# A change to a kernel

A Trainium2 kernel in raw Bass for eight cores. Each change is traced through the code before it is run; then its result is given, and at the end why.

## The inputs

The reference program's inputs, by name, type and shape, before any split over the cores:

~~~text
x: float32 [4, 512, 512]
ctx_1024: float32 [4, 512, 256]
L0_xattn_in_proj_w: float32 [512, 256]
L0_xattn_conv_w: float32 [512, 4]
L0_xattn_conv_b: float32 [512]
L0_xattn_x_proj_w: float32 [48, 512]
L0_xattn_dt_proj_w: float32 [512, 16]
L0_xattn_dt_proj_b: float32 [512]
L0_xattn_A_log: float32 [512, 16]
L0_xattn_D: float32 [512]
L0_ffn_lut: float32 [16]
L0_ffn_gate_idx: int32 [1376, 512]
L0_ffn_up_idx: int32 [1376, 512]
L0_ffn_down_idx: int32 [512, 1376]
~~~

## The kernel

This version passes the check below. Parts that the changes do not touch are left out, as marked.

~~~python
from contextlib import ExitStack
import concourse.bass as bass
import concourse.mybir as mybir
ALU = mybir.AluOpType
ACT = mybir.ActivationFunctionType
AX = mybir.AxisListType
F32 = mybir.dt.float32
F16 = mybir.dt.float16
I32 = mybir.dt.int32
I16 = mybir.dt.int16
P = 128
EPS = 1e-5
INTER = 1376
CORES = 8
def mamba_ffn(nc, ctx_t, x_gate, x_own, win_t, conv_w, conv_b, xproj_t, dt_t, dt_b, a_log, d_skip, lut_rep, shape_c,
              idx_gu, idx_dn, out):
    DM, L = ctx_t.shape
    DI = win_t.shape[1]
    DS = a_log.shape[1]
    DR = dt_t.shape[0]
    KC = conv_w.shape[1]
    NX = xproj_t.shape[1]
    TO, HID = x_own.shape
    ET, KM, TT, ST = DI // P, DM // P, TO // P, HID // P
    OWN = L - TO
    NLUT = 16
    NPAIR = NLUT // 2
    HALF = P // 2
    KG = HID // HALF
    JT = -(-INTER // P)
    NH = 2 * JT
    GRP = 2
    NGRP = DS // GRP
    SLOTS = 3
    ACT_LESS = (2,)
    FAR, EVEN = 2, 6
    LAG = 3
    HSLOTS = 4
    RING = 3
    DVE_OUT = (4, 8, 10, 14, 15)
    POOL_OUT = tuple(n for n in range(DS) if n not in DVE_OUT)
    ACT_AFF = 5
    PLANES = NLUT // 2
    def rows(j):
        return min(P, INTER - j * P)
    def gu_col(s):
        return sum(KG * rows(t // 2) for t in range(s))
    def units(s):
        w = KG * rows(s // 2)
        return [(c, min(512, w - c)) for c in range(0, w, 512)]
    def unit_no(s):
        return sum(len(units(t)) for t in range(s))
    b_d = nc.dram_tensor("b_scratch", [DS, L], F32, kind="Internal").ap()
    ctx = ExitStack()
    with ctx:
        def sem(name):
            return ctx.enter_context(nc.semaphore(name))
        def sb(name, shape, dt=F32, stack=ctx):
            return stack.enter_context(nc.sbuf_tensor(name, shape, dt))
        bank = [ctx.enter_context(nc.psum_tensor(f"bank{i}", [P, 512], F32)) for i in range(8)]
        w_gu = sb("w_gu", [P, 2 * KG * INTER], F16)
        idx_d = sb("idx_d", [P, JT, HID], I16)
        delta = sb("delta", [P, ET, L])
        du = sb("du", [P, ET, L])
        x1 = sb("x1", [P, TT, HID])
        gz = sb("gz", [P, TT, DI])
        acc_d = sb("acc_d", [P, TT, DI])
# ... lines 68 to 82 left out
        lut_lo = sb("lut_lo", [P, NPAIR])
        table = sb("table", [P, PLANES, P], F16)
        lut_i = sb("lut_i", [P, 2], I32)
        sc = sb("sc", [P, 8])
        out_scale, tanh_scale = sc[:, 0:1], sc[:, 1:2]
        half = sb("half", [P, ST])
        neg_ident = sb("neg_ident", [P, P], F16)
# ... lines 90 to 94 left out
        nsc = sb("nsc", [P, 4, TT])
        zn = x1[:].rearrange("p a (b t) -> p (a b) t", t=TO)
        z_tanh = acc_p[:].rearrange("p a (b t) -> p (a b) t", t=TO)
        with ExitStack() as before:
            ctx_sb = sb("ctx_sb", [P, KM, L], stack=before)
            win_sb = sb("win_sb", [P, KM, DI], stack=before)
            xpad = sb("xpad", [P, ET, L + KC - 1], stack=before)
            conv_diag = sb("conv_diag", [P, 2, KC, P], stack=before)
            warm = sb("warm", [P, 512], F16, stack=before)
            d_diag = sb("d_diag", [P, ET, P], stack=before)
            u_sb = sb("u_sb", [P, ET, L], stack=before)
            v_half = sb("v_half", [P, ET, L], stack=before)
            v_tanh = sb("v_tanh", [P, ET, L], stack=before)
            xg_sb = sb("xg_sb", [P, ST, HID], stack=before)
            xproj_sb = sb("xproj_sb", [P, ET, NX], stack=before)
            dt_sb = sb("dt_sb", [DR, DI], stack=before)
            xdbl = sb("xdbl", [NX, L], stack=before)
        with ExitStack() as scanning:
            dec = sb("dec", [P, SLOTS, ET, L], stack=scanning)
            h = sb("h", [P, HSLOTS, ET, L], stack=scanning)
            b_rows = sb("b_rows", [P, 2, GRP, L], stack=scanning)
            y_part = sb("y_part", [P, 2, TT, DI], stack=scanning)
        wd_hi = sb("wd_hi", [P, JT, HID], F16)
        wd_lo = sb("wd_lo", [P, JT, HID], F16)
        sb("gap", [P, SLOTS * ET * L - JT * HID])
        pair = sb("pair", [P, 2, NPAIR, HID])
        bit0 = sb("bit0", [P, 2, HID], I16)
        bits = sb("bits", [P, 3, HID], I16)
        sb("rest", [P, 2 * GRP * L + 2 * TT * DI - 5 * HID // 2])
        with ExitStack() as decoding:
            plane = sb("plane", [P, 2, PLANES, KG * P], F16, stack=decoding)
            idx_in = sb("idx_in", [P, 2, KG * P], I32, stack=decoding)
            idx_s = sb("idx_s", [P, 2, KG * P], I16, stack=decoding)
        xn = sb("xn", [P, TT, KG, 2, HALF])
        xt_hi = sb("xt_hi", [P, KG, TO], F16)
        xt_lo = sb("xt_lo", [P, KG, TO], F16)
        g_tanh = sb("g_tanh", [P, RING, TO])
        u_gate = sb("u_gate", [P, RING, TO])
        q_gate = sb("q_gate", [P, RING, TO])
        h_hi = sb("h_hi", [P, JT, TO], F16)
        sb("under_planes", [P, PLANES * KG * P - TT * HID * 2 - KG * TO - 3 * RING * TO - JT * TO // 2])
        out_sb = sb("out_sb", [P, TT, HID])
        h_lo = sb("h_lo", [P, JT, TO], F16)
        names = """warm_ready ctx_loaded win_loaded cw_loaded vec_loaded consts_loaded lut_loaded xg_loaded proj_loaded
            x_loaded
            idxd_loaded half_ready pad_zero setup_act diag_ready lut_step table_ready xp_ready xpad_ready v_ready
            vh_ready u_ready xdbl_ready xdbl_copied dt_ready abs_ready relu_ready exp_ready w_ready t_ready ln_ready
            lnt_ready delta_ready du_ready ctt_ready ct_ready ud_ready ud_copied zstat zpow zn_ready ztanh_ready
            gz_ready gzt_ready gz_copied b_stored idx_cast planes_ready unit_ready unit_copied db_done dec_done scan_done
            ht_ready yp_ready accp_done accd_done yz_done x1_ready fin_stat npow xn_ready xnt_ready xhi_ready
            xsub_ready xlo_ready negi_ready
            bit0_ready masks_ready pairs_act pairs_pool picked level wdhi_ready wdlo_ready gu_ready us_ready q_ready
            hs_ready hhi_ready hlo_ready dn_ready out_ready out_stored""".split()
        S = {name: sem(name) for name in names}
        idx_loaded = [sem(f"idx_loaded{i}") for i in range(2)]
        conv_step = [sem(f"conv_step{i}") for i in range(2)]
        b_loaded = [sem(f"b_loaded{i}") for i in range(2)]
        block = ctx.enter_context(nc.Block())
        DEC_BANK = (0, 1, 2)
        CONV_BANK = (7, 3, 4, 5)
        CONV_PE = 2
        XP_ORDER = (2, 3, 0, 1)
        U_ORDER = (0, 2, 3, 1)
        WARM = 14
        GU_BANK = (7, 0, 1, 2)
        OUT_BANK = (3, 4)
        GATE_AT = (4, 6)
        EARLY = {"softplus": 0, "skip": 2}
        IN_SCAN = 4
        SCAN_STEPS = [min(NH, IN_SCAN + (n * (NH - IN_SCAN)) // (DS - 1)) for n in range(DS + 1)]
        assert SCAN_STEPS[DS] == NH
        def early(place):
            order = list(EARLY)
            nxt = order.index(place) + 1
            return range(EARLY[place], EARLY[order[nxt]] if nxt < len(order) else IN_SCAN)
        def act_lines(j):
            return ACT_AFF - (j in ACT_LESS)
        def act_before(j):
            return sum(act_lines(i) for i in range(j))
        def gates_at(j):
            return [i for i in range(JT) if min(i + (i < EVEN) + (i < FAR), JT - 2) == j]
        def turn_bank(n, tt):
            return bank[3 + 2 * (n % 2) + tt]
        @block.sync
        def _(sp):
            def load_idx(s):
                if s >= 2:
                    sp.wait_ge(S["idx_cast"], s - 1)
                w = KG * rows(s // 2)
                sp.dma_start(idx_in[:, s % 2, 0:w], idx_gu[:, gu_col(s):gu_col(s) + w]).then_inc(idx_loaded[s % 2], 16)
            sp.dma_start(ctx_sb[:], ctx_t.rearrange("(k p) l -> p k l", p=P)).then_inc(S["ctx_loaded"], 16)
            sp.dma_start(win_sb[:], win_t.rearrange("(k p) e -> p k e", p=P)).then_inc(S["win_loaded"], 16)
            sp.dma_start(xg_sb[:], x_gate.rearrange("(s p) h -> p s h", p=P)).then_inc(S["xg_loaded"], 16)
            sp.dma_start(xproj_sb[:], xproj_t.rearrange("(t p) k -> p t k", p=P)).then_inc(S["proj_loaded"], 16)
            sp.dma_start(dt_sb[:], dt_t).then_inc(S["proj_loaded"], 16)
            load_idx(0)
            load_idx(1)
            load_idx(2)
            load_idx(3)
            sp.wait_ge(S["xdbl_copied"], 1)
            sp.dma_start(b_d, xdbl[DR:DR + DS, :]).then_inc(S["b_stored"], 16)
            sp.wait_ge(S["b_stored"], 16)
            sp.wait_ge(S["u_ready"], ET)
            sp.wait_ge(S["zn_ready"], ST)
            sp.wait_ge(S["ctt_ready"], 1)
            for g in range(NGRP):
                if g >= 2:
                    for s in range(SCAN_STEPS[(g - 2) * GRP], SCAN_STEPS[(g - 1) * GRP]):
                        if s + 2 < NH:
                            load_idx(s + 2)
                    sp.wait_ge(S["db_done"], (g - 1) * GRP)
                sp.dma_start(b_rows[:, g % 2], b_d[g * GRP:(g + 1) * GRP, :].partition_broadcast(P))\
                    .then_inc(b_loaded[g % 2], 16)
                if g == 1:
                    for s in range(4, IN_SCAN + 2):
                        load_idx(s)
            for s in range(SCAN_STEPS[DS - 2 * GRP], NH - 2):
                load_idx(s + 2)
            sp.wait_ge(S["idx_cast"], NH)
            sp.dma_start(out_sb[:], x_own.rearrange("(c p) h -> p c h", p=P)).then_inc(S["x_loaded"], 16)
            for tt in range(TT):
                sp.wait_ge(S["out_ready"], tt + 1)
                sp.dma_start(out[tt * P:(tt + 1) * P, :], out_sb[:, tt, :]).then_inc(S["out_stored"], 16)
            sp.wait_ge(S["out_stored"], TT * 16)
        @block.gpsimd
        def _(pool):
# ... lines 221 to 231 left out
            for st in range(ST):
                pool.tensor_scalar(zn[:, st, :], xg_sb[:, st, 0:TO], zsc[:, 1, st:st + 1], zsc[:, 3, st:st + 1],
                                   ALU.add, ALU.mult).then_inc(S["zn_ready"], 1)
            pool.dma_start(idx_d[:], idx_dn.rearrange("p (j h) -> p j h", j=JT)).then_inc(S["idxd_loaded"], 16)
            def state(n):
                if n == 0:
                    pool.wait_ge(S["du_ready"], 2 * ET)
                    pool.wait_ge(S["ud_ready"], TT)
                g = n // GRP
                if n % GRP == 0:
                    pool.wait_ge(b_loaded[g % 2], 16 * (g // 2 + 1))
                if n >= HSLOTS:
                    pool.wait_ge(S["ht_ready"], (n - HSLOTS + 1) * TT)
                pool.tensor_tensor(h[:, n % HSLOTS], du[:],
                                   b_rows[:, g % 2, n % GRP:n % GRP + 1, :].to_broadcast([P, ET, L]),
                                   ALU.mult).then_inc(S["db_done"], 1)
            def add_up(n):
                k = POOL_OUT.index(n)
                pool.wait_ge(S["yp_ready"], (k + 1) * TT)
                if k == 1:
                    pool.tensor_tensor(acc_p[:], y_part[:, 0], y_part[:, 1], ALU.add).then_inc(S["accp_done"], 1)
                elif k > 1:
                    pool.wait_ge(S["accp_done"], k - 1)
                    pool.tensor_tensor(acc_p[:], acc_p[:], y_part[:, k % 2], ALU.add).then_inc(S["accp_done"], 1)
            for n in range(DS):
                state(n)
                if n >= LAG and n - LAG in POOL_OUT:
                    add_up(n - LAG)
            for n in range(DS - LAG, DS):
                if n in POOL_OUT:
                    add_up(n)
            def lines(j):
                pool.wait_ge(S["bit0_ready"], j + 1)
                if j < 2:
                    pool.wait_ge(S["ht_ready"], (DS - 2 + 2 * j) * TT)
                if j >= 2:
                    pool.wait_ge(S["level"], j - 1)
                for k in range(act_lines(j), NPAIR):
                    pool.tensor_scalar(pair[:, j % 2, k, :], bit0[:, j % 2, :], lut_d[:, k:k + 1],
                                       lut_all[:, 2 * k:2 * k + 1], ALU.mult, ALU.add).then_inc(S["pairs_pool"], 1)
            def low_down(j):
                pool.wait_ge(S["wdhi_ready"], j + 1)
                pool.tensor_tensor(wd_lo[:, j, :], pair[:, j % 2, 0, :], wd_hi[:, j, :], ALU.subtract)\
                    .then_inc(S["wdlo_ready"], 1)
            def gated(j):
                r = rows(j)
                pool.wait_ge(S["q_ready"], j + 1)
                pool.wait_ge(S["us_ready"], j + 1)
                pool.tensor_tensor(q_gate[0:r, j % RING, :], q_gate[0:r, j % RING, :], u_gate[0:r, j % RING, :],
                                   ALU.mult).then_inc(S["hs_ready"], 1)
            def low_h(j):
                r = rows(j)
                pool.wait_ge(S["hhi_ready"], j + 1)
                pool.tensor_tensor(h_lo[0:r, j, :], q_gate[0:r, j % RING, :], h_hi[0:r, j, :], ALU.subtract)\
                    .then_inc(S["hlo_ready"], 1)
            pool.wait_ge(S["accp_done"], len(POOL_OUT) - 1)
            pool.wait_ge(S["gz_copied"], TT)
            pool.wait_ge(S["x_loaded"], 16)
            for tt in range(TT):
                pool.tensor_tensor(acc_p[:, tt], acc_p[:, tt], gz[:, tt], ALU.mult).then_inc(S["yz_done"], 1)
                pool.wait_ge(S["yz_done"], 2 * tt + 1)
                pool.tensor_tensor(acc_p[:, tt], acc_p[:, tt], out_sb[:, tt], ALU.add).then_inc(S["yz_done"], 1)
            lines(0)
            pool.wait_ge(S["fin_stat"], 4)
            pool.tensor_tensor(nsc[:, 2, :], nsc[:, 0, :], half[:, 0:TT], ALU.pow).then_inc(S["npow"], 1)
            pool.wait_ge(S["npow"], 1)
            pool.tensor_scalar(nsc[:, 3, :], nsc[:, 2, :], 256.0, 1.0, ALU.mult, ALU.mult).then_inc(S["npow"], 1)
            lines(1)
            lines(2)
            for j in range(JT - 1):
                low_down(j)
                for i in gates_at(j - 1):
                    low_h(i)
                for i in gates_at(j):
                    gated(i)
                if 1 <= j < JT - 2:
                    lines(j + 2)
            low_h(JT - 2)
            low_h(JT - 1)
        @block.scalar
        def _(act):
            act.dma_start(cw[:], conv_w.rearrange("(t p) k -> p t k", p=P)).then_inc(S["cw_loaded"], 16)
            act.dma_start(consts[:], shape_c).then_inc(S["consts_loaded"], 16)
            act.dma_start(lut_in[:], lut_rep).then_inc(S["lut_loaded"], 16)
            with nc.allow_non_contiguous_dma(reason="512 numbers each"):
                for i, v in enumerate((conv_b, dt_b, d_skip)):
                    act.dma_start(vec[:, i, :], v.rearrange("(t p) -> p t", p=P)).then_inc(S["vec_loaded"], 16)
            act.dma_start(neg_a[:], a_log.rearrange("(t p) n -> p t n", p=P)).then_inc(S["vec_loaded"], 16)
            def copy_units(s):
                for i, (c, w) in enumerate(units(s)):
                    k = unit_no(s) + i
                    act.wait_ge(S["unit_ready"], k + 1)
                    act.copy(w_gu[:, gu_col(s) + c:gu_col(s) + c + w], bank[DEC_BANK[k % 3]][:, 0:w])\
                        .then_inc(S["unit_copied"], 1)
            def cast(s):
                act.wait_ge(idx_loaded[s % 2], 16 * (s // 2 + 1))
                if s >= 2:
                    act.wait_ge(S["planes_ready"], (s - 1) * PLANES)
                w = KG * rows(s // 2)
                act.activation(idx_s[:, s % 2, 0:w], idx_in[:, s % 2, 0:w], ACT.Identity, bias=below)\
                    .then_inc(S["idx_cast"], 1)
            def decay(n):
                if n == 0:
                    act.wait_ge(S["v_ready"], CONV_PE)
                    act.wait_ge(S["ud_ready"], TT)
                if n >= SLOTS:
                    act.wait_ge(S["scan_done"], (n - SLOTS + 1) * ET)
                for et in range(ET):
                    if n == 0:
                        act.wait_ge(S["delta_ready"], et + 1)
                    act.activation(dec[:, n % SLOTS, et, :], delta[:, et, :], ACT.Exp,
                                   scale=neg_a[:, et, n:n + 1]).then_inc(S["dec_done"], 1)
            for i, et in enumerate(XP_ORDER):
                act.wait_ge(S["xp_ready"], i + 1)
                act.copy(xpad[:, et, KC - 1:], bank[3 + et][:]).then_inc(S["xpad_ready"], 1)
            act.wait_ge(S["consts_loaded"], 16)
            cast(0)
# ... lines 349 to 354 left out
            for et in U_ORDER:
                if et < CONV_PE:
                    act.wait_ge(S["v_ready"], et + 1)
                    v = bank[CONV_BANK[et]][:]
                else:
                    act.wait_ge(conv_step[et - CONV_PE], KC)
                    v = delta[:, et, :]
                act.activation(v_half[:, et, :], v, ACT.Identity, scale=0.5, bias=cb_half[:, et:et + 1])\
                    .then_inc(S["vh_ready"], 1)
                act.activation(v_tanh[:, et, :], v, ACT.Tanh, scale=0.5, bias=cb_half[:, et:et + 1])\
                    .then_inc(S["vh_ready"], 1)
            act.wait_ge(S["xdbl_ready"], 1)
            act.copy(xdbl[:], bank[6][0:NX, :]).then_inc(S["xdbl_copied"], 1)
            for et in range(ET):
                act.wait_ge(S["dt_ready"], et + 1)
                act.wait_ge(S["u_ready"], U_ORDER.index(et) + 1)
                act.activation(v_half[:, et, :], bank[CONV_BANK[et]][:], ACT.Abs, bias=vec[:, 1, et:et + 1])\
                    .then_inc(S["abs_ready"], 1)
                act.activation(delta[:, et, :], bank[CONV_BANK[et]][:], ACT.Relu, bias=vec[:, 1, et:et + 1])\
                    .then_inc(S["relu_ready"], 1)
                act.wait_ge(S["abs_ready"], et + 1)
                act.activation(v_half[:, et, :], v_half[:, et, :], ACT.Exp, scale=-1.0).then_inc(S["exp_ready"], 1)
            act.wait_ge(S["ctt_ready"], 1)
            act.copy(ct[:], bank[6][:, 0:TT * NX].rearrange("p (t k) -> p t k", k=NX)[:, :, DR + DS:NX])\
                .then_inc(S["ct_ready"], 1)
            for et in range(ET):
# ... lines 381 to 386 left out
            for tt in range(TT):
                act.wait_ge(S["ud_ready"], tt + 1)
                act.copy(acc_d[:, tt, :], bank[3 + tt][:]).then_inc(S["ud_copied"], 1)
            act.wait_ge(S["zn_ready"], ST)
            act.activation(z_tanh, zn, ACT.Tanh).then_inc(S["ztanh_ready"], 1)
            def weigh(n):
                k = POOL_OUT.index(n)
                for tt in range(TT):
                    act.wait_ge(S["ht_ready"], n * TT + tt + 1)
                    if k >= 2:
                        act.wait_ge(S["accp_done"], max(k - 2, 1))
                    act.activation(y_part[:, k % 2, tt, :], turn_bank(n, tt)[:], ACT.Identity,
                                   scale=ct[:, tt, n:n + 1]).then_inc(S["yp_ready"], 1)
            for s in early("skip"):
                copy_units(s)
                cast(s + 2)
            decay(1)
            for n in range(DS):
                if n + 2 < DS:
                    decay(n + 2)
                if n - 1 in GATE_AT:
                    tt = GATE_AT.index(n - 1)
                    act.wait_ge(S["gzt_ready"], tt + 1)
                    act.copy(gz[:, tt, :], bank[7][:]).then_inc(S["gz_copied"], 1)
                if n >= 1 and n - 1 in POOL_OUT:
                    weigh(n - 1)
                for s in range(SCAN_STEPS[n], SCAN_STEPS[n + 1]):
                    copy_units(s)
                    if s + 2 < NH:
                        cast(s + 2)
            if DS - 1 in POOL_OUT:
                weigh(DS - 1)
            def lines(j):
                act.wait_ge(S["bit0_ready"], j + 1)
                if j < 2:
                    act.wait_ge(S["ht_ready"], (DS - 2 + 2 * j) * TT)
                for k in reversed(range(act_lines(j))):
                    if j >= 2 and k == act_lines(j) - 1:
                        act.wait_ge(S["level"], j - 1)
                    if j >= 2 and k == 0:
                        act.wait_ge(S["wdlo_ready"], j - 1)
                    act.activation(pair[:, j % 2, k, :], bit0[:, j % 2, :], ACT.Identity, scale=lut_d[:, k:k + 1],
                                   bias=lut_all[:, 2 * k:2 * k + 1]).then_inc(S["pairs_act"], 1)
            def high_down(j):
                act.wait_ge(S["level"], j + 1)
                if j == 0:
                    act.wait_ge(S["scan_done"], DS * ET)
                act.copy(wd_hi[:, j, :], pair[:, j % 2, 0, :]).then_inc(S["wdhi_ready"], 1)
            def gate(j):
                r = rows(j)
                act.wait_ge(S["gu_ready"], j + 1)
                if j >= RING:
                    act.wait_ge(S["q_ready"], j - RING + 1)
                    act.wait_ge(S["hs_ready"], j - RING + 1)
                act.activation(g_tanh[0:r, j % RING, :], bank[GU_BANK[j % 4]][0:r, 0:TO], ACT.Tanh,
                               scale=tanh_scale[0:r, :])
                act.activation(u_gate[0:r, j % RING, :], bank[GU_BANK[j % 4]][0:r, TO:2 * TO], ACT.Identity,
                               scale=2.0 ** -42).then_inc(S["us_ready"], 1)
            def high_h(j):
                r = rows(j)
                act.wait_ge(S["hs_ready"], j + 1)
                act.copy(h_hi[0:r, j, :], q_gate[0:r, j % RING, :]).then_inc(S["hhi_ready"], 1)
            lines(0)
            lines(1)
            for g in range(KG // 2):
                act.wait_ge(S["xnt_ready"], g + 1)
                act.copy(xt_hi[:, 2 * g:2 * g + 2, :], bank[3 + g][:].rearrange("p (a t) -> p a t", t=TO))\
                    .then_inc(S["xhi_ready"], 1)
            for g in range(KG // 2):
                act.wait_ge(S["xsub_ready"], g + 1)
                act.copy(xt_lo[:, 2 * g:2 * g + 2, :], bank[3 + g][:].rearrange("p (a t) -> p a t", t=TO))\
                    .then_inc(S["xlo_ready"], 1)
            for j in range(JT - 1):
                for i in gates_at(j):
                    gate(i)
                high_down(j)
                for i in gates_at(j - 1):
                    high_h(i)
                if j + 2 < JT:
                    lines(j + 2)
            high_h(JT - 2)
            high_h(JT - 1)
            high_down(JT - 1)
        @block.vector
        def _(dve):
            dve.memset(warm[:], 0.0).then_inc(S["warm_ready"], 1)
            dve.wait_ge(S["consts_loaded"], 16)
            dve.wait_ge(S["cw_loaded"], 16)
            for et in range(CONV_PE):
                for k in range(KC):
                    dve.tensor_scalar(conv_diag[:, et, k, :], ident, cw[:, et, k:k + 1], None, ALU.mult)\
                        .then_inc(S["diag_ready"], 1)
            step = S["lut_step"]
            dve.wait_ge(S["lut_loaded"], 16)
# ... lines 481 to 491 left out
            dve.tensor_scalar(lut_s[:], lut_in[:], lut_i[:, 1:2].bitcast(F32), 2.0 ** 10, ALU.mult, ALU.mult)\
                .then_inc(step, 1)
            dve.tensor_scalar(tanh_scale, lut_i[:, 0:1].bitcast(F32), 2.0 ** -19, None, ALU.mult).then_inc(step, 1)
            dve.tensor_scalar(sc[:, 4:5], lut_i[:, 0:1].bitcast(F32), lut_i[:, 0:1].bitcast(F32), None, ALU.mult)\
                .then_inc(step, 1)
# ... lines 497 to 499 left out
            twos = lut_all.rearrange("p (j two) -> p j two", two=2)
            dve.tensor_tensor(lut_d[:], twos[:, :, 1], twos[:, :, 0], ALU.subtract).then_inc(step, 1)
            dve.tensor_copy(lut_hi16[:], lut_half).then_inc(step, 1)
            dve.wait_ge(step, 10)
            dve.tensor_copy(lut_hi[:], lut_hi16[:]).then_inc(step, 1)
            dve.wait_ge(step, 11)
            dve.tensor_tensor(lut_lo[:], lut_half, lut_hi[:], ALU.subtract).then_inc(step, 1)
            dve.wait_ge(step, 12)
            for q in range(PLANES):
                dve.tensor_scalar(table[:, q, 0:HALF], stripe[:, 0:HALF], lut_hi[:, q:q + 1], None, ALU.mult)\
                    .then_inc(S["table_ready"], 1)
                dve.tensor_scalar(table[:, q, HALF:P], stripe[:, HALF:P], lut_lo[:, q:q + 1], None, ALU.mult)\
                    .then_inc(S["table_ready"], 1)
            def planes(s):
                w = KG * rows(s // 2)
                dve.wait_ge(S["idx_cast"], s + 1)
                if s >= 2:
                    dve.wait_ge(S["unit_ready"], unit_no(s - 1))
                for q in range(PLANES):
                    dve.tensor_scalar(plane[:, s % 2, q, 0:w], idx_s[:, s % 2, 0:w], float(q), None,
                                      ALU.is_equal).then_inc(S["planes_ready"], 1)
# ... lines 521 to 551 left out
            for et in range(ET):
# ... lines 553 to 555 left out
                dve.scalar_tensor_tensor(v_half[:, et, :], du[:, et, :], 1.0, v_half[:, et, :],
                                         ALU.subtract, ALU.subtract).then_inc(S["t_ready"], 1)
            for et in range(ET):
                dve.wait_ge(S["t_ready"], et + 1)
                dve.wait_ge(S["relu_ready"], et + 1)
                dve.tensor_tensor(delta[:, et, :], delta[:, et, :], v_half[:, et, :], ALU.subtract)\
                    .then_inc(S["lnt_ready"], 1)
            for et in range(ET):
# ... lines 564 to 577 left out
            def scans(n):
                dve.wait_ge(S["db_done"], n + 1)
                dve.wait_ge(S["dec_done"], (n + 1) * ET)
                for et in range(ET):
                    dve.tensor_tensor_scan(h[:, n % HSLOTS, et, :], dec[:, n % SLOTS, et, :],
                                           h[:, n % HSLOTS, et, :], 0.0, ALU.mult, ALU.add).then_inc(S["scan_done"], 1)
            def outputs(n):
                k = DVE_OUT.index(n)
                for tt in range(TT):
                    dve.wait_ge(S["ht_ready"], n * TT + tt + 1)
                    if k == 0:
                        dve.wait_ge(S["ud_copied"], tt + 1)
                        dve.wait_ge(S["ct_ready"], 1)
                    else:
                        dve.wait_ge(S["accd_done"], (k - 1) * TT + tt + 1)
                    dve.scalar_tensor_tensor(acc_d[:, tt, :], turn_bank(n, tt)[:], ct[:, tt, n:n + 1],
                                             acc_d[:, tt, :], ALU.mult, ALU.add).then_inc(S["accd_done"], 1)
# ... lines 595 to 598 left out
                for s in range(SCAN_STEPS[n], SCAN_STEPS[n + 1]):
                    planes(s)
            def lowest_bit(j):
                if j == 0:
                    dve.wait_ge(S["idxd_loaded"], 16)
                    dve.wait_ge(S["db_done"], DS)
                if j >= 2:
                    dve.wait_ge(S["pairs_act"], act_before(j - 1))
                    dve.wait_ge(S["pairs_pool"], (j - 1) * NPAIR - act_before(j - 1))
                dve.tensor_scalar(bit0[:, j % 2, :], idx_d[:, j, :], 1, None, ALU.bitwise_and)\
                    .then_inc(S["bit0_ready"], 1)
            def mask(j, i):
                if j >= 1:
                    if i < 2:
                        dve.wait_ge(S["picked"], 2 * (j - 1) + i + 1)
                    else:
                        dve.wait_ge(S["level"], j)
                dve.tensor_scalar(bits[:, i, :], idx_d[:, j, :], 2 << i, None, ALU.bitwise_and)\
                    .then_inc(S["masks_ready"], 1)
            def select(j):
                dve.wait_ge(S["pairs_act"], act_before(j + 1))
                dve.wait_ge(S["pairs_pool"], (j + 1) * NPAIR - act_before(j + 1))
                for i, inc in ((0, S["picked"]), (1, S["picked"]), (2, S["level"])):
                    k = NPAIR >> (i + 1)
                    dst = pair[:, j % 2].rearrange("p (k two r) w -> p k two r w", two=2, r=1 << i)
                    dve.wait_ge(S["masks_ready"], 3 * j + i + 1)
                    if i:
                        dve.wait_ge(S["picked"], 2 * j + i)
                    dve.copy_predicated(dst[:, :, 0, 0, :], bits[:, i:i + 1, :].to_broadcast([P, k, HID]),
                                        dst[:, :, 1, 0, :]).then_inc(inc, 1)
                    if i == 0 and j + 2 < JT:
                        lowest_bit(j + 2)
                    if i and j + 1 < JT:
                        mask(j + 1, i - 1)
            def gate(j):
                r = rows(j)
                dve.wait_ge(S["us_ready"], j + 1)
                if j >= RING:
                    dve.wait_ge(S["hlo_ready"], j - RING + 1)
                dve.scalar_tensor_tensor(q_gate[0:r, j % RING, :], g_tanh[0:r, j % RING, :], 1.0,
                                         bank[GU_BANK[j % 4]][0:r, 0:TO], ALU.add, ALU.mult).then_inc(S["q_ready"], 1)
            lowest_bit(0)
            if DS - 1 in DVE_OUT:
                outputs(DS - 1)
            lowest_bit(1)
            dve.wait_ge(S["accd_done"], len(DVE_OUT) * TT)
            dve.wait_ge(S["gzt_ready"], TT)
            dve.wait_ge(S["gz_copied"], TT)
            for tt in range(TT):
                dve.tensor_tensor(x1[:, tt], acc_d[:, tt], gz[:, tt], ALU.mult).then_inc(S["x1_ready"], 1)
            for tt in range(TT):
                dve.wait_ge(S["x1_ready"], TT + tt)
                dve.wait_ge(S["yz_done"], 2 * tt + 2)
                dve.tensor_tensor(x1[:, tt], x1[:, tt], acc_p[:, tt], ALU.add).then_inc(S["x1_ready"], 1)
                if tt == 0:
                    for i in range(3):
                        mask(0, i)
                dve.wait_ge(S["x1_ready"], TT + tt + 1)
                m = dve.bn_stats(stats2[:, tt, :], x1[:, tt, :])
            m.then_inc(S["fin_stat"], 1)
            dve.wait_ge(S["fin_stat"], 1)
            for tt in range(TT):
                m = dve.bn_aggr(mv2[:, tt, :], stats2[:, tt, :])
            m.then_inc(S["fin_stat"], 1)
            dve.wait_ge(S["fin_stat"], 2)
            dve.tensor_scalar(nsc[:, 0, :], mv2[:, :, 1], EPS, None, ALU.add).then_inc(S["fin_stat"], 1)
            dve.tensor_scalar(nsc[:, 1, :], mv2[:, :, 0], -1.0, None, ALU.mult).then_inc(S["fin_stat"], 1)
            dve.wait_ge(S["npow"], 2)
            dve.wait_ge(S["unit_ready"], unit_no(NH))
            for tt in range(TT):
                dve.tensor_scalar(xn[:, tt], x1[:, tt].rearrange("p (g w) -> p g w", w=HALF).unsqueeze(2)
                                  .broadcast_to([P, KG, 2, HALF]), nsc[:, 1, tt:tt + 1], nsc[:, 3, tt:tt + 1],
                                  ALU.add, ALU.mult).then_inc(S["xn_ready"], 1)
            select(0)
            mask(1, 2)
            for j in range(1, JT):
                select(j)
                for i in gates_at(j):
                    gate(i)
                if j + 1 < JT:
                    mask(j + 1, 2)
            dve.wait_ge(S["wdhi_ready"], JT)
            dve.wait_ge(S["wdlo_ready"], JT - 1)
            dve.tensor_tensor(wd_lo[:, JT - 1, :], pair[:, (JT - 1) % 2, 0, :], wd_hi[:, JT - 1, :], ALU.subtract)\
                .then_inc(S["wdlo_ready"], 1)
            for tt in range(TT):
                dve.wait_ge(S["dn_ready"], tt + 1)
                dve.scalar_tensor_tensor(out_sb[:, tt, :], bank[OUT_BANK[tt]][:], out_scale, x1[:, tt, :],
                                         ALU.mult, ALU.add).then_inc(S["out_ready"], 1)
        @block.tensor
        def _(pe):
            def decode(s):
                for i, (c, w) in enumerate(units(s)):
                    k = unit_no(s) + i
                    if k >= 3:
                        pe.wait_ge(S["unit_copied"], k - 2)
                    for q in range(PLANES):
                        if i == 0:
                            pe.wait_ge(S["planes_ready"], s * PLANES + q + 1)
                        if s == 0 and i == 0:
                            pe.wait_ge(S["table_ready"], 2 * q + 2)
                        m = pe.matmul(bank[DEC_BANK[k % 3]][:, 0:w], table[:, q, :], plane[:, s % 2, q, c:c + w],
                                      start=(q == 0), stop=(q == PLANES - 1))
                    m.then_inc(S["unit_ready"], 1)
            pe.wait_ge(S["warm_ready"], 1)
            for _ in range(WARM):
                pe.matmul(bank[0][:], warm[:, 0:P], warm[:], start=True, stop=True)
            pe.wait_ge(S["ctx_loaded"], 16)
            pe.wait_ge(S["win_loaded"], 16)
            for et in XP_ORDER:
                for k in range(KM):
                    m = pe.matmul(bank[3 + et][:], win_sb[:, k, et * P:(et + 1) * P], ctx_sb[:, k, :],
                                  start=(k == 0), stop=(k == KM - 1))
                m.then_inc(S["xp_ready"], 1)
            pe.wait_ge(S["pad_zero"], ET)
            for et in range(CONV_PE):
                pe.wait_ge(S["diag_ready"], (et + 1) * KC)
                pe.wait_ge(S["xpad_ready"], XP_ORDER.index(et) + 1)
                for k in range(KC):
                    m = pe.matmul(bank[CONV_BANK[et]][:], conv_diag[:, et, k, :], xpad[:, et, k:k + L],
                                  start=(k == 0), stop=(k == KC - 1))
                m.then_inc(S["v_ready"], 1)
            pe.wait_ge(S["proj_loaded"], 32)
            pe.wait_ge(S["xpad_ready"], ET)
            for i, et in enumerate(U_ORDER):
                pe.wait_ge(S["u_ready"], i + 1)
                m = pe.matmul(bank[6][0:NX, :], xproj_sb[:, et, :], u_sb[:, et, :],
                              start=(i == 0), stop=(i == ET - 1))
            m.then_inc(S["xdbl_ready"], 1)
            pe.wait_ge(S["xdbl_copied"], 1)
            for et in range(ET):
                if et < CONV_PE:
                    pe.wait_ge(S["vh_ready"], 2 * U_ORDER.index(et) + 2)
                pe.matmul(bank[CONV_BANK[et]][:], dt_sb[:, et * P:(et + 1) * P], xdbl[0:DR, :],
                          start=True, stop=True).then_inc(S["dt_ready"], 1)
            for tt in range(TT):
                m = pe.transpose(bank[6][:, tt * NX:(tt + 1) * NX], xdbl[:, OWN + tt * P:OWN + (tt + 1) * P],
                                 ident[0:NX, 0:NX])
            m.then_inc(S["ctt_ready"], 1)
# ... lines 738 to 741 left out
            for tt in range(TT):
                for et in range(ET):
                    m = pe.matmul(bank[3 + tt][:, et * P:(et + 1) * P], u_sb[:, et, OWN + tt * P:OWN + (tt + 1) * P],
                                  d_diag[:, et, :], start=True, stop=True)
                m.then_inc(S["ud_ready"], 1)
            for s in early("skip"):
                decode(s)
            def turn_gate(tt):
                pe.wait_ge(S["gz_ready"], 1)
                if tt:
                    pe.wait_ge(S["gz_copied"], tt)
                for st in range(ST):
                    m = pe.transpose(bank[7][:, st * P:(st + 1) * P], zn[:, st, tt * P:(tt + 1) * P], ident)
                m.then_inc(S["gzt_ready"], 1)
            def turn(n):
# ... lines 757 to 762 left out
                    elif n - 2 in POOL_OUT:
                        pe.wait_ge(S["yp_ready"], POOL_OUT.index(n - 2) * TT + tt + 1)
                    else:
                        pe.wait_ge(S["accd_done"], DVE_OUT.index(n - 2) * TT + tt + 1)
                    for et in range(ET):
                        if tt == 0:
                            pe.wait_ge(S["scan_done"], n * ET + et + 1)
                        m = pe.transpose(turn_bank(n, tt)[:, et * P:(et + 1) * P],
                                         h[:, n % HSLOTS, et, OWN + tt * P:OWN + (tt + 1) * P], ident)
                    m.then_inc(S["ht_ready"], 1)
            for n in range(DS):
                turn(n)
                if n in GATE_AT:
                    turn_gate(GATE_AT.index(n))
                for s in range(SCAN_STEPS[n], SCAN_STEPS[n + 1]):
                    decode(s)
            pe.wait_ge(S["yp_ready"], len(POOL_OUT) * TT)
            pe.wait_ge(S["accd_done"], len(DVE_OUT) * TT)
            pe.wait_ge(S["xn_ready"], TT)
            for g in range(KG // 2):
                for i in range(2 * TT):
                    a, tt = i // TT, i % TT
                    m = pe.matmul(bank[3 + g][:, i * P:(i + 1) * P],
                                  xn[:, tt, 2 * g + a].rearrange("p two w -> p (two w)"), ident, is_transpose=True,
                                  start=(i == 0), stop=(i == 2 * TT - 1))
                m.then_inc(S["xnt_ready"], 1)
            pe.wait_ge(S["negi_ready"], 1)
            for g in range(KG // 2):
                pe.wait_ge(S["xhi_ready"], g + 1)
                pe.matmul(bank[3 + g][:], neg_ident[:], xt_hi[:, 2 * g:2 * g + 2, :].rearrange("p a t -> p (a t)"),
                          start=False, stop=True, skip_group_check=True).then_inc(S["xsub_ready"], 1)
            def gate_up(j):
                r = rows(j)
                if j == 0:
                    pe.wait_ge(S["unit_copied"], unit_no(NH))
                if j >= 4:
                    pe.wait_ge(S["q_ready"], j - 3)
                    pe.wait_ge(S["us_ready"], j - 3)
                for part in range(2):
                    c0 = gu_col(2 * j + part)
                    for g in range(KG):
                        if j == 0 and part == 0:
                            pe.wait_ge(S["xlo_ready"], g // 2 + 1)
                        for i, v in enumerate((xt_hi, xt_lo)):
                            m = pe.matmul(bank[GU_BANK[j % 4]][0:r, part * TO:(part + 1) * TO],
                                          w_gu[:, c0 + g * r:c0 + (g + 1) * r], v[:, g, :],
                                          start=(g == 0 and i == 0), stop=(g == KG - 1 and i == 1))
                m.then_inc(S["gu_ready"], 1)
            def down(j):
                r = rows(j)
                pe.wait_ge(S["hlo_ready"], j + 1)
                pe.wait_ge(S["wdlo_ready"], j + 1)
                if j == 0:
                    pe.wait_ge(S["xlo_ready"], KG // 2)
                for tt in range(TT):
                    toks = slice(tt * P, (tt + 1) * P)
                    for i, (v, w) in enumerate(((h_hi, wd_hi), (h_lo, wd_hi), (h_hi, wd_lo))):
                        m = pe.matmul(bank[OUT_BANK[tt]][:], v[0:r, j, toks], w[0:r, j, :],
                                      start=(j == 0 and i == 0), stop=(j == JT - 1 and i == 2))
                    if j == JT - 1:
                        m.then_inc(S["dn_ready"], 1)
            for j in range(JT):
                gate_up(j)
                if j >= 4:
                    down(j - 4)
            for j in range(JT - 4, JT):
                down(j)
def build(nc, shapes):
    args = [nc.dram_tensor(f"in_{k}", shape, dt, kind="ExternalInput").ap() for k, shape, dt in shapes]
    out = nc.dram_tensor("out_0", [256, 512], F32, kind="ExternalOutput").ap()
    mamba_ffn(nc, *args, out)
def kernel(x, ctx_1024, L0_xattn_in_proj_w, L0_xattn_conv_w, L0_xattn_conv_b, L0_xattn_x_proj_w,
           L0_xattn_dt_proj_w, L0_xattn_dt_proj_b, L0_xattn_A_log, L0_xattn_D, L0_ffn_lut,
           L0_ffn_gate_idx, L0_ffn_up_idx, L0_ffn_down_idx):
# ... lines 837 to 840 left out
    def lay(a):
        return np.ascontiguousarray(np.asarray(a))
# ... lines 843 to 860 left out
    lut_rep = lay(np.concatenate([np.concatenate([np.tile(lut[:nl], (half, 1)), np.tile(lut[nl:], (half, 1))], axis=0),
                                  np.tile(lut, (part, 1))], axis=1))
# ... lines 863 to 895 left out
~~~

## The check

Each version is built for the chip and then run in the instruction-level simulator with its race detector on. The run must end, and the outputs must be finite and agree with the reference within bounds. A version can fail by a data race, a semaphore race, a deadlock, NaN or inf, wrong values, a read of memory that it has not written, or a refusal by the build. The simulator fills memory that was never written with NaN and refuses most reads of bytes that still belong to an earlier tile.

## Change 1, to the kernel above

~~~diff
--- before.py
+++ after.py
@@ -129,10 +129,9 @@
         xt_hi = sb("xt_hi", [P, KG, TO], F16)
         xt_lo = sb("xt_lo", [P, KG, TO], F16)
         g_tanh = sb("g_tanh", [P, RING, TO])
-        u_gate = sb("u_gate", [P, RING, TO])
         q_gate = sb("q_gate", [P, RING, TO])
         h_hi = sb("h_hi", [P, JT, TO], F16)
-        sb("under_planes", [P, PLANES * KG * P - TT * HID * 2 - KG * TO - 3 * RING * TO - JT * TO // 2])
+        sb("under_planes", [P, PLANES * KG * P - TT * HID * 2 - KG * TO - 2 * RING * TO - JT * TO // 2])
         out_sb = sb("out_sb", [P, TT, HID])
         h_lo = sb("h_lo", [P, JT, TO], F16)
         names = """warm_ready ctx_loaded win_loaded cw_loaded vec_loaded consts_loaded lut_loaded xg_loaded proj_loaded
@@ -143,7 +142,7 @@
             gz_ready gzt_ready gz_copied b_stored idx_cast planes_ready unit_ready unit_copied db_done dec_done scan_done
             ht_ready yp_ready accp_done accd_done yz_done x1_ready fin_stat npow xn_ready xnt_ready xhi_ready
             xsub_ready xlo_ready negi_ready
-            bit0_ready masks_ready pairs_act pairs_pool picked level wdhi_ready wdlo_ready gu_ready us_ready q_ready
+            bit0_ready masks_ready pairs_act pairs_pool picked level wdhi_ready wdlo_ready gu_ready tanh_ready q_ready
             hs_ready hhi_ready hlo_ready dn_ready out_ready out_stored""".split()
         S = {name: sem(name) for name in names}
         idx_loaded = [sem(f"idx_loaded{i}") for i in range(2)]
@@ -273,17 +272,6 @@
                 pool.wait_ge(S["wdhi_ready"], j + 1)
                 pool.tensor_tensor(wd_lo[:, j, :], pair[:, j % 2, 0, :], wd_hi[:, j, :], ALU.subtract)\
                     .then_inc(S["wdlo_ready"], 1)
-            def gated(j):
-                r = rows(j)
-                pool.wait_ge(S["q_ready"], j + 1)
-                pool.wait_ge(S["us_ready"], j + 1)
-                pool.tensor_tensor(q_gate[0:r, j % RING, :], q_gate[0:r, j % RING, :], u_gate[0:r, j % RING, :],
-                                   ALU.mult).then_inc(S["hs_ready"], 1)
-            def low_h(j):
-                r = rows(j)
-                pool.wait_ge(S["hhi_ready"], j + 1)
-                pool.tensor_tensor(h_lo[0:r, j, :], q_gate[0:r, j % RING, :], h_hi[0:r, j, :], ALU.subtract)\
-                    .then_inc(S["hlo_ready"], 1)
             pool.wait_ge(S["accp_done"], len(POOL_OUT) - 1)
             pool.wait_ge(S["gz_copied"], TT)
             pool.wait_ge(S["x_loaded"], 16)
@@ -300,14 +288,8 @@
             lines(2)
             for j in range(JT - 1):
                 low_down(j)
-                for i in gates_at(j - 1):
-                    low_h(i)
-                for i in gates_at(j):
-                    gated(i)
                 if 1 <= j < JT - 2:
                     lines(j + 2)
-            low_h(JT - 2)
-            low_h(JT - 1)
         @block.scalar
         def _(act):
             act.dma_start(cw[:], conv_w.rearrange("(t p) k -> p t k", p=P)).then_inc(S["cw_loaded"], 16)
@@ -437,11 +419,8 @@
                 act.wait_ge(S["gu_ready"], j + 1)
                 if j >= RING:
                     act.wait_ge(S["q_ready"], j - RING + 1)
-                    act.wait_ge(S["hs_ready"], j - RING + 1)
                 act.activation(g_tanh[0:r, j % RING, :], bank[GU_BANK[j % 4]][0:r, 0:TO], ACT.Tanh,
-                               scale=tanh_scale[0:r, :])
-                act.activation(u_gate[0:r, j % RING, :], bank[GU_BANK[j % 4]][0:r, TO:2 * TO], ACT.Identity,
-                               scale=2.0 ** -42).then_inc(S["us_ready"], 1)
+                               scale=tanh_scale[0:r, :]).then_inc(S["tanh_ready"], 1)
             def high_h(j):
                 r = rows(j)
                 act.wait_ge(S["hs_ready"], j + 1)
@@ -632,11 +611,19 @@
                         mask(j + 1, i - 1)
             def gate(j):
                 r = rows(j)
-                dve.wait_ge(S["us_ready"], j + 1)
+                dve.wait_ge(S["tanh_ready"], j + 1)
                 if j >= RING:
                     dve.wait_ge(S["hlo_ready"], j - RING + 1)
                 dve.scalar_tensor_tensor(q_gate[0:r, j % RING, :], g_tanh[0:r, j % RING, :], 1.0,
                                          bank[GU_BANK[j % 4]][0:r, 0:TO], ALU.add, ALU.mult).then_inc(S["q_ready"], 1)
+                dve.wait_ge(S["q_ready"], j + 1)
+                dve.scalar_tensor_tensor(q_gate[0:r, j % RING, :], bank[GU_BANK[j % 4]][0:r, TO:2 * TO], 2.0 ** -42,
+                                         q_gate[0:r, j % RING, :], ALU.mult, ALU.mult).then_inc(S["hs_ready"], 1)
+            def low_h(j):
+                r = rows(j)
+                dve.wait_ge(S["hhi_ready"], j + 1)
+                dve.tensor_tensor(h_lo[0:r, j, :], q_gate[0:r, j % RING, :], h_hi[0:r, j, :], ALU.subtract)\
+                    .then_inc(S["hlo_ready"], 1)
             lowest_bit(0)
             if DS - 1 in DVE_OUT:
                 outputs(DS - 1)
@@ -677,6 +664,8 @@
                     gate(i)
                 if j + 1 < JT:
                     mask(j + 1, 2)
+                for i in gates_at(j):
+                    low_h(i)
             dve.wait_ge(S["wdhi_ready"], JT)
             dve.wait_ge(S["wdlo_ready"], JT - 1)
             dve.tensor_tensor(wd_lo[:, JT - 1, :], pair[:, (JT - 1) % 2, 0, :], wd_hi[:, JT - 1, :], ALU.subtract)\
@@ -796,8 +785,7 @@
                 if j == 0:
                     pe.wait_ge(S["unit_copied"], unit_no(NH))
                 if j >= 4:
-                    pe.wait_ge(S["q_ready"], j - 3)
-                    pe.wait_ge(S["us_ready"], j - 3)
+                    pe.wait_ge(S["hs_ready"], j - 3)
                 for part in range(2):
                     c0 = gu_col(2 * j + part)
                     for g in range(KG):
~~~

### Trace

1. Hunks in the diff's order.
- Allocation: `u_gate` goes, and `under_planes` subtracts `2 * RING * TO` instead of `3 * RING * TO`.
- Names: `us_ready` goes, `tanh_ready` comes.
- Pool: `gated` and `low_h` go, with all their calls.
- Scalar `gate`: the wait on `hs_ready` goes, as does the `u_gate` activation; the Tanh now increments `tanh_ready`.
- Vector `gate`: waits `tanh_ready`, and gains a self-wait on `q_ready` and a second `scalar_tensor_tensor` that increments `hs_ready`. `low_h` is now a vector function.
- Vector main loop: `low_h(i)` for `gates_at(j)` at the end of trip j.
- Tensor `gate_up`: for j >= 4, one wait on `hs_ready` replaces those on `q_ready` and `us_ready`.

2. Space. TO is 256 (`out` is [256, 512]) and RING is 3. `u_gate` took 3 * 256 = 768 fp32 per partition. The filler grows by RING * TO = 768 fp32. The total is unchanged, and `out_sb` and `h_lo` keep their addresses. `q_gate` and `h_hi` move down 3072 bytes, still over the plane region. Their writers come after `xn` is made, which follows `unit_ready` at `unit_no(NH)`, so the decode planes have been consumed by then.

3. Names. Does any printed line still use `us_ready` or `u_gate`? The Pool, scalar, vector and tensor uses are all removed or replaced. `tanh_ready` has one writer, scalar `gate`, once per j, and one wait, vector `gate`, at j + 1. Counts agree.

4. Operands of the new instruction. In0 is `bank[GU_BANK[j % 4]][0:r, TO:2 * TO]`, columns 256 to 511 in PSUM. The scalar is an immediate. In1 and the output are `q_gate` in SBUF, fp32. A VectorE instruction may take at most one tensor from PSUM, as the Trainium skill's PSUM page states, and this has one. The first instruction's write of `q_gate` is read back after `dve.wait_ge(S["q_ready"], j + 1)`, so the same-engine read after write is held by a semaphore. The value (tanh + 1) * gate * up * 2^-42 is the same product as before.

5. PSUM reuse. `gate_up(4)` waits `hs_ready` >= 1, incremented by the last reader of bank 7 in `gate(0)`. The scalar read of that bank precedes it through `tanh_ready`. That closes banks 7, 0, 1, 2 for reuse. Within one j, the scalar Tanh finishes before the vector reads begin.

6. Ring reuse. `g_tanh` slot 0 is rewritten by scalar `gate(3)` after `q_ready` >= 1, its only reader. `q_gate` slot 0 is rewritten by vector `gate(3)` after `hlo_ready` >= 1. That comes from `low_h(0)`, which itself waited on `hhi_ready` >= 1, so both readers of the slot are done.

7. The gate schedule. JT = ceil(1376 / 128) = 11. The value `i + (i < 6) + (i < 2)` capped at 9 gives: i=0 at 2; 1 and 2 at 3; 3 at 4; 4 at 5; 5 and 6 at 6; 7 at 7; 8 at 8; 9 and 10 at 9. Nothing is at 0, 1 or 10.

8. Block removed from Pool: which waits went with it? Its old order let Pool stall on `hhi_ready` for index i in trip j + 1, through `gates_at(j - 1)`. The new vector call uses `gates_at(j)` in trip j, one trip sooner. Does the scalar engine supply `hhi_ready` that soon?

9. The scalar loop, which the diff leaves in its order, is per trip: `gate(i)` for `gates_at(j)`, then `high_down(j)`, then `high_h(i)` for `gates_at(j - 1)`, then `lines(j + 2)`. By hand:
- Trip 0: `high_down(0)` waits `level` >= 1; no `high_h`.
- Trip 1: `high_down(1)` waits `level` >= 2; no `high_h`.
- Trip 2: `gate(0)`, then `high_down(2)` waits `level` >= 3; `gates_at(1)` is empty; `lines(4)`.
- Trip 3: `gate(1)`, `gate(2)`, then `high_down(3)` with `act.wait_ge(S["level"], j + 1)`, that is `level` >= 4; only after it `high_h(0)`, which gives `hhi_ready` = 1.

10. The vector engine, with `level` incremented once per `select` at i = 2:
- `select(0)`: `level` 1. `select(1)`: `level` 2.
- Trip 2: `select(2)`: `level` 3. `gate(0)` waits `tanh_ready` >= 1. Scalar trip 2 supplies that without needing `level` 3, since its `gate(0)` stands before `high_down(2)`. Then `q_ready` 1, `hs_ready` 1, `mask(3, 2)`, and `low_h(0)` with `dve.wait_ge(S["hhi_ready"], j + 1)`, here >= 1.
- Trip 3 would run `select(3)`, giving `level` 4.

11. Could `hhi_ready` reach 1 another way? Its only increment is in scalar `high_h`, called in the scalar loop and twice after it. The first call on that in-order queue is in trip 3, behind `high_down(3)`. Could `level` reach 4 another way? It is incremented only in `select`, and `select(3)` stands behind `low_h(0)` on the vector queue. So vector waits for `hhi_ready` 1, which waits for `level` 4, which waits for vector. The cycle closes. No timing avoids it, since both waits come before the increments on their own streams.

12. Do the other engines rescue or fail sooner? Tensor runs `gate_up(4)` once `hs_ready` is 1, then `down(0)`, which waits `hlo_ready` >= 1, never given; it blocks too. Pool runs `low_down(0)` to `low_down(2)`, then waits `wdhi_ready` >= 4 in `low_down(3)`, which scalar never posts. Neither increments `level` or `hhi_ready`. A middle trip would have the same shape: `low_h(3)` in trip 4 needs scalar trip 5 behind `level` >= 6.

13. Is anything before the block unordered? `pair` slots are rewritten by `lines(j)` behind `level` and `wdlo_ready`, unchanged, and `wdlo_ready` is still posted by Pool for early j. The steps above show no race before the stop. The lines left out do not lie in this cycle.

14. Weighing. The new PSUM operand, the ring reuse and the space all hold. The placing of `low_h(0)` in vector trip 2, before `select(3)`, against scalar `high_h(0)` behind `high_down(3)`, stops on every schedule: `level` stays at 3 and `hhi_ready` at 0. The forecast is a deadlock.

Verdict before the run: it deadlocks (chance of passing: 2 in 100).

### Result

The version deadlocked.

~~~text
DeadlockException: Deadlock detected!
simulate(): machine quiescent with 9 timeline(s) still parked — deadlock:
  Core 0: DVE waits for ACT, ACT waits for DVE.
  Core 0: DVE is stuck at I-1444 (TensorTensor, kernel.py:625): hhi_ready (Sem179) is 0 and must be >= 1. ACT I-750 (TensorCopy, kernel.py:427) would add 1, but comes 1 instruction after I-748, where ACT is stuck; 10 more instructions would add to it.
  Core 0: ACT is stuck at I-748 (TensorCopy, kernel.py:416): level (Sem172) is 3 and must be >= 4. DVE I-1459 (CopyPredicated, kernel.py:606) would add 1, but comes 9 instructions after I-1444, where DVE is stuck; 7 more instructions would add to it.
  Core 0: PE is stuck at I-2743 (EventSemaphore, just before kernel.py:808): hlo_ready (Sem180) is 0 and must be >= 1. DVE I-1444 (TensorTensor, kernel.py:625) would add 1, but DVE is stuck at it; 10 more instructions would add to it.
  Core 0: PL is stuck at I-260 (TensorTensor, kernel.py:273): wdhi_ready (Sem173) is 3 and must be >= 4. ACT I-748 (TensorCopy, kernel.py:416) would add 1, but ACT is stuck at it; 7 more instructions would add to it.
  Core 0: SP is stuck at I-122 (DMACopy, kernel.py:216): out_ready (Sem182) is 0 and must be >= 1. DVE I-1657 (TensorScalarPtr, kernel.py:675) would add 1, but comes 122 instructions after I-1444, where DVE is stuck; 1 more instruction would ad
~~~

## Trying a fix

Step 11 found it: DVE, in the added `low_h` with `hhi_ready` 0 of 1, and ACT, in `high_down(3)` with `level` 3 of 4, are the message's cycle. `low_h` must trail by one trip, as `high_h` does; PE, PL and SP merely queue behind.

~~~diff
--- before.py
+++ after.py
@@ -665,5 +665,5 @@
                 if j + 1 < JT:
                     mask(j + 1, 2)
-                for i in gates_at(j):
+                for i in gates_at(j - 1):
                     low_h(i)
             dve.wait_ge(S["wdhi_ready"], JT)
~~~

`select(j)` now posts `level` j + 1 before `low_h` asks for `high_h` of the same scalar trip. Trips 3 to 10 cover indices 0 to 10 once each, the last two in trip 10. The risk is ring reuse: `gate(i)` needs `low_h(i - 3)`, which always falls in an earlier trip, even for 5, 6, 9 and 10. `down` asks for older indices still. Space is unchanged; a hidden race or a left-out line is the remaining doubt. Chance of passing: 93 in 100.

The patched version passed the check.

The run confirms that calling `low_h` through `gates_at(j - 1)` ends the deadlock and that the outputs agree; the patched version was not run on a chip. The patch cures the fault and adds no wait. It keeps every part of the change; only each vector `low_h` call comes one trip later, so `hlo_ready` may be posted later. The printed code shows no second place to mend.

## Why change 1 failed

The rule that decides is that an engine takes its queue in order, so a blocked wait also holds every increment behind it. It follows from the code's blocking waits and from the Trainium skill's PSUM page, which calls the ScalarE and VectorE queues strict FIFO. Before the change, `low_h` stood on Pool behind `low_down(j)`, off the queue that posts `level`. A chip would therefore hang too (not run).

The trace in hindsight. Steps 9 to 11 decided it, with step 7 supplying the schedule. Step 12 also named where PE and Pool park. The patched version keeps the new PSUM operand, the moved buffers and the `tanh_ready` and `hs_ready` waits, so the simulator accepts what steps 2 to 6 closed; for the chip those stay not run. Nothing in the cycle rested on a left-out line.

To carry over. When a stage moves to another engine's loop, write down which trip of the partner's loop posts the count it waits for and which counts the partner waits for before that post. Where the stage's new queue itself posts one of those counts, the new wait must come after that increment.
